# A change to a kernel

A Trainium2 kernel in raw Bass. Each change is traced through the code before it is run; then its result is given, and at the end why.

## The inputs

From the reference program:

~~~python
kernel_name = 'mk_prb_d1_jaxref_r8_32df17'
~~~

The reference program's inputs, by name, type and shape:

~~~text
L0_attn_x: float32 [8, 1024, 128]
L0_attn_W_off: float32 [128, 64]
L0_attn_b_off: float32 [64]
L0_attn_W_attn: float32 [128, 32]
L0_attn_b_attn: float32 [32]
L0_attn_W_out: float32 [128, 128]
L0_attn_b_out: float32 [128]
L0_ffn_router_w: float32 [8, 128]
L0_ffn_expert_bias: float32 [8]
L0_ffn_w1: float32 [8, 256, 128]
L0_ffn_w3: float32 [8, 256, 128]
L0_ffn_w2: float32 [8, 128, 256]
L0_ffn_sw1: float32 [2, 256, 128]
L0_ffn_sw3: float32 [2, 256, 128]
L0_ffn_sw2: float32 [2, 128, 256]
~~~

## The kernel

This version passes the check below. Parts that the changes do not touch are left out, as marked.

~~~python
from contextlib import ExitStack
import numpy as np
import concourse.bass as bass
from concourse import mybir
ALU = mybir.AluOpType
ACT = mybir.ActivationFunctionType
AX = mybir.AxisListType
F32 = mybir.dt.float32
F16 = mybir.dt.float16
I32 = mybir.dt.int32
I16 = mybir.dt.int16
U32 = mybir.dt.uint32
P = 128
BATCH, SEQ = 8, 1024
TOK = BATCH * SEQ
NT = TOK // P
BLK = 512
TPB = BLK // P
NB = TOK // BLK
TPS = SEQ // P
HEADS, POINTS = 8, 4
HP = HEADS * POINTS
E, NSH, HID = 8, 2, 256
NE = E + NSH
CHOICES = 2
PROJ = 2 * HP + E
NQ = 8
RING = 4
RUNS = [(0, 1, 8), (1, 7, 8), (1, 2, 7), (2, 6, 8), (2, 3, 6), (3, 5, 8), (3, 4, 5), (4, 5, 8), (5, 7, 8), (5, 6, 7), (6, 7, 8)]
PAIRS = [(u, v) for u, lo, hi in RUNS for v in range(lo, hi)]
NPAIR = len(PAIRS)
NEWS = [set(PAIRS[g]) - set(PAIRS[g - 1]) for g in range(1, NPAIR)]
assert len(set(PAIRS)) == NPAIR == E * (E - 1) // 2 and all(len(n) == 1 for n in NEWS)
COMER = [None] + [min(n) for n in NEWS]
EXTRAS = NPAIR - 1
TILES = NT
MAIN_STEPS = TILES // 2
XTILES = (EXTRAS + 1) // 2
STEPS = MAIN_STEPS + XTILES
SLOTS = TILES * P
ROWW = 137
CW, DEST = 128, 136
UNROLL = 8
FIELD = 3
PER_WORD = 5
HALF = 3
PER_LOAD = 5
WORDS = -(-TILES // PER_WORD)
XS = 4096.0
WS = 64.0
EPS = 1e-5
LO16, HI16 = 16, 8
GRP = 8
NG = HP // GRP
W1, W3, W2 = 0, HID, 2 * HID
WCOL = 3 * HID
UNITS = TOK // BLK * NSH * 2
ROUND = 8
PARTS = [(0, 2), (2, 5), (5, 10), (10, 16)]
PART_OF = [k for k, (lo, hi) in enumerate(PARTS) for _ in range(lo, hi)]
ROOT_AT = {1: 1, 2: 4, 3: 9}
COPY_FROM = 6
CSUM_BLOCK = 8
ATT = 4
APAIRS = NT // 2
TURNS = 4
ROWS_UNIT = 4
GAP_UNIT, SEG_UNIT, TAB_UNIT, TABLE_UNIT, LOGIT_UNIT, SIZE_UNIT = 3, 6, 10, 12, 12, 14
SPREAD_UNIT = UNITS - 4
REG_LOAD = 4
PACE_FROM, PACE = 9, 50
ADDS = 3
AHEAD, OUT_SEMS = 8, 8
EXTRA_FROM = 8
class Job:
    def __init__(self, t=None, i=None):
        self.t, self.i = t, i
        self.main = t is not None
        self.step = t // 2 if self.main else MAIN_STEPS + i
        self.turns = not self.main or t % 2 == 0
        self.experts = 2 if self.main else min(2, EXTRAS - 2 * i)
        self.cols = self.experts * HID
JOBS = ([Job(t=t) for t in range(EXTRA_FROM)] + [Job(i=i) for i in range(XTILES)]
        + [Job(t=t) for t in range(EXTRA_FROM, TILES)])
NJOB = len(JOBS)
TURN_ORDER = [job.step for job in JOBS if job.turns]
# ... lines 87 to 92 left out
FIRST_OF_TURN = [min(q for q in range(NJOB) if JOBS[q].turn == n) for n in range(STEPS)]
WRITE_AT = [min(n for n in range(AHEAD, STEPS) if FIRST_OF_TURN[n - AHEAD + 1] >= TPB * (i + 1) // ADDS + 3) for i in range(NB)]
LAST_EXTRA = max(job.place for job in JOBS if not job.main)
LAST_OF_TURN = [max(q for q in range(NJOB) if JOBS[q].turn == n) for n in range(STEPS)]
def comes_back(a):
    return max([g for g in range(a) if COMER[a] in PAIRS[g]], default=-1)
# ... lines 99 to 131 left out
def past(t, k):
    return not isinstance(t, int) or t >= k
def pipeline(eng, total, unroll, peel, parts, begin=lambda g: None):
    last = max(lag for lag, _ in parts)
    full = total // unroll
    for s in range(unroll * peel):
        if s % unroll == 0:
            begin(s // unroll)
        for lag, part in parts:
            if s >= lag:
                part((s - lag) // unroll, (s - lag) % unroll)
    if peel < full:
        with eng.Fori(peel, full) as g:
            begin(g)
            for r in range(unroll):
                for lag, part in parts:
                    part(g + (r - lag) // unroll, (r - lag) % unroll)
    for s in range(unroll * full, total + last):
        if s % unroll == 0:
            begin(s // unroll)
        for lag, part in parts:
            if s - lag < total:
                part((s - lag) // unroll, (s - lag) % unroll)
def straight(lo, hi, parts):
    for s in range(lo, hi):
        for lag, part, first, last in parts:
            if first <= s - lag < last:
                part((s - lag) // ROUND, (s - lag) % ROUND)
def rounds(eng, lo, hi, parts):
    with eng.Fori(lo, hi) as g:
        for u in range(ROUND):
            for lag, part, _, _ in parts:
                part(g + (u - lag) // ROUND, (u - lag) % ROUND)
def layer_kernel(nc, x, wall, wproj, bproj, w_out, b_out, const, out, sorted_rows, y_rows):
    with ExitStack() as ctx:
        def sb(name, shape, dt):
            return ctx.enter_context(nc.sbuf_tensor(name, shape, dt))
        def sem(name):
            return ctx.enter_context(nc.semaphore(name))
        pAB = ctx.enter_context(nc.psum_tensor("pAB", [P, 4, 512], F32))
        pA, pB = pAB[:, 0:2, :], pAB[:, 2:4, :]
        pY = ctx.enter_context(nc.psum_tensor("pY", [P, 2, 512], F32))
        pV = ctx.enter_context(nc.psum_tensor("pV", [P, 2, 512], F32))
        base = sb("base", [P, NT, P], F32)
        rows = sb("rows", [P, NT, ROWW], I32)
# ... lines 177 to 219 left out
        active = sb("active", [P, NPAIR], F32)
        slot = sb("slot", [P, NT], I32)
        first_x = sb("first_x", [P, 2 * BATCH], F32)
        tab16 = sb("tab16", [P, 2], F16)
        tab_f = sb("tab_f", [P, 2 + 2 * E], F32)
        words = sb("words", [1, 4, WORDS], I32)
        aw = sb("aw", [P, 2, TPB, NG, HI16, GRP], F32)
        aw_row = aw[:].rearrange("p s t g b h -> p (s t g b h)")
        tab_scr = aw_row[:, 2 * NT * HEADS:2 * NT * HEADS + (2 + 2 * E) * NPAIR].rearrange("p (m g) -> p m g", g=NPAIR)
        count = aw_row[:, 15 * P:16 * P]
        wmax = aw_row[:, 0:2 * NT * HEADS].rearrange("p (k t h) -> p k t h", k=2, h=HEADS)
        fl16 = [free_hi[:, NT * HP:].bitcast(F16), hot_row[:, 0:NT * HP]]
        idx = free_lo[:, NT * HP:].bitcast(I16)
        size = scratch_b.rearrange("p (t k) -> p t k", k=HP)
        whole = scratch_a.bitcast(I32).rearrange("p (t k) -> p t k", k=HP)
        signs = hot_row[:, 2 * NT * HP:3 * NT * HP].rearrange("p (t k) -> p t k", k=HP)
        offsets = proj[:, :, 0:HP]
        weight = proj[:, :, HP:2 * HP]
        proj_i16 = proj[:].bitcast(I16)
        ilo, ihi = proj_i16[:, :, 0:HP], proj_i16[:, :, HP:2 * HP]
        table = sb("table", [P, BATCH, 2, HI16 * GRP], F16)
        attn = sb("attn", [P, 2, 8], F32)
        attn_all = sb("attn_all", [P, NT], F32)
        xr = rows[:].rearrange("p (r k) w -> p r k w", k=2)
        xrT = units[:, 4:6, :].bitcast(F16).rearrange("p i c -> p (i c)").rearrange("p (r k s c) -> p r k s c", r=RING, k=2, s=2)
        xe = proj[:].bitcast(I32).rearrange("p t c -> p (t c)")[:, 0:EXTRAS * ROWW].rearrange("p (a w) -> p a w", w=ROWW)
        yt = xT[:].bitcast(F32).rearrange("p i s (t c) -> p (i s t) c", c=P)
        spread = hot_row[:, 0:TILES * 2 * E].rearrange("p (t m) -> p t m", m=2 * E)
        sides = early[:, 512:1536].rearrange("p (t k e) -> p t k e", k=2, e=E)
        share_w = early[:, 1536:1664].rearrange("p (t k) -> p t k", k=2)
        side_scr = early[:, 1664:1728].rearrange("p (r t k e) -> p r t k e", r=2, t=2, k=2)
        extra_w = early[:, 1728:1728 + NPAIR]
        small = sb("small", [P, RING, P], F32)
        vscr = small[:].rearrange("p (t r) c -> p t (r c)", t=2)
        tsel = small[:].rearrange("p r c -> p (r c)").bitcast(F16).rearrange("p (g c) -> p g c", g=BATCH * 2)
        rows16 = rows[:].bitcast(F16)
        rows32 = rows[:].bitcast(F32)
        xr16 = xr.bitcast(F16)
        xr32 = xr.bitcast(F32)
        xe16 = xe.bitcast(F16)
# ... lines 260 to 314 left out
        tsel_ready = sem("tsel_ready")
        first_done = sem("first_done")
        table_done = sem("table_done")
        table_ready = sem("table_ready")
        csum_done = sem("csum_done")
        sorted_in = sem("sorted_in")
        l1 = sem("l1")
        silu_done = sem("silu_done")
        hf_done = sem("hf_done")
        l2 = sem("l2")
        y_read = sem("y_read")
        hot_ready = sem("hot_ready")
        aw_ready = sem("aw_ready")
        hot_turned = [sem(f"hot_turned{r}") for r in range(TURNS)]
        v_done = sem("v_done")
        v_read = sem("v_read")
        attn_saved = sem("attn_saved")
# ... lines 332 to 351 left out
        def rows_landed(eng, step):
            n = TURN_ORDER.index(step)
            before = sum(1 if s < MAIN_STEPS else min(2, EXTRAS - 2 * (s - MAIN_STEPS)) for s in TURN_ORDER[n % AHEAD:n + 1:AHEAD])
            eng.wait_ge(d_in[n % AHEAD], 16 * before)
        def rows16_of(job, k):
            return xr16[:, job.step, k] if job.main else xe16[:, 2 * job.i + k]
        block = ctx.enter_context(nc.Block())
        @block.sync
        def _(sp):
            for q in range(NQ):
                sp.dma_start(base_blk[:, NB // NQ * q:NB // NQ * (q + 1), :],
                             x_blk[NB // NQ * q:NB // NQ * (q + 1)].rearrange("i p w -> p i w")).then_inc(x_in[q], 16)
                if q == NQ // 2 - 1:
                    for r in range(2):
                        sp.dma_start(wraw[:, r, 0:W2], wall[r, :, 0:W2]).then_inc(w_in[r], 16)
            for dst, src in [(wo[:], w_out), (bo_raw[:], b_out.broadcast_to([P, P]))] + [(c[k][:], const[k]) for k in const if k != "ident"]:
                sp.dma_start(dst, src).then_inc(const_in, 16)
            for r in range(2):
                sp.dma_start(second[:, :, r, :], wall[r, :, W2:WCOL].rearrange("p (h c) -> p h c", h=2)).then_inc(w2_ready, 16)
            sp.wait_ge(scratch_free, 1)
            for e in range(NSH, NE):
                sp.dma_start(second[:, :, e, :], wall[e, :, W2:WCOL].rearrange("p (h c) -> p h c", h=2)).then_inc(w2_ready, 16)
            def load_first(e):
                sp.dma_start(wraw[:, e % 2, 0:W2], wall[e, :, 0:W2]).then_inc(w_in[e % 2], 16)
            for e in range(NSH, 2 * NSH):
                sp.wait_ge(w_split, e - 1)
                load_first(e)
            for m in range(APAIRS):
                if m % 4 == 0:
                    sp.wait_ge(hot_ready, m // 4 + 1)
                if m >= TURNS:
                    sp.wait_ge(v_done, m + 1 - TURNS)
                sp.dma_start(hotT[:, m % TURNS].rearrange("p (k c) -> p k c", c=P),
                             hot[:, m // 4 % 2, 2 * (m % 4):2 * (m % 4) + 2].rearrange("p s g b h -> p (s g b h)"),
                             transpose=True).then_inc(hot_turned[m % TURNS], 16)
                if m % 4 == 3 and 2 * NSH + m // 4 < NE:
                    e = 2 * NSH + m // 4
                    sp.wait_ge(w_split, e - 1)
                    load_first(e)
            def write_block(i):
                sp.wait_ge(attn_added, i + 1)
                sp.dma_start(out_blk[i], base_blk[:, i, :]).then_inc(out_done, 16)
            def load_extra(a, landed):
                with sp.register(f"extra{a}") as tile:
                    sp.reg_load(tile, segi[0:1, 1, a:a + 1])
                    at = nc.s_assert_within(sp.snap(tile), 0, TILES - 1, skip_runtime_bounds_check_because="clamped")
                    sp.dma_start(xe[:, a - 1], sorted_tiles[bass.ds(at, 1)].rearrange("o p w -> p (o w)")).then_inc(landed, 16)
            sp.wait_ge(sorted_in, 16 * NT)
            for n, step in enumerate(TURN_ORDER):
                if n >= AHEAD:
                    sp.wait_ge(d_turn, n + 1 - AHEAD)
                if step < MAIN_STEPS:
                    sp.dma_start(xr[:, step], sorted_steps[step]).then_inc(d_in[n % AHEAD], 16)
                else:
                    if step == MAIN_STEPS:
                        sp.wait_ge(hot_ready, BATCH)
                        sp.wait_ge(aw_ready, 2 * BATCH)
                        sp.wait_ge(extras_ready, 1)
                    for a in range(2 * (step - MAIN_STEPS) + 1, min(2 * (step - MAIN_STEPS) + 2, EXTRAS) + 1):
                        load_extra(a, d_in[n % AHEAD])
                for i in range(NB):
                    if n == WRITE_AT[i]:
                        write_block(i)
            sp.wait_ge(out_done, 16 * NB)
        @block.tensor
        def _(pe):
# ... lines 418 to 472 left out
            def first_products(b, u):
                n, x, h = 8 * b + u, (u // 2) % 2, u % 2
                if past(n, 2):
                    pe.wait_ge(hf_done, n - 1)
                xi = lambda s: xT[:, bass.ds(2 * b + u // 4, 1), s, :].rearrange("p o c -> p (o c)")
                for bank, col in ((pA, W1), (pB, W3)):
                    w = slice(col + h * P, col + (h + 1) * P)
                    pe.matmul(bank[:, u % 2, :], whi[:, x, w], xi(0), start=True, stop=False)
                    pe.matmul(bank[:, u % 2, :], whi[:, x, w], xi(1), start=False, stop=False)
                    mm = pe.matmul(bank[:, u % 2, :], wlo[:, x, w], xi(0), start=False, stop=True)
                mm.then_inc(l1, 1)
# ... lines 484 to 496 left out
            def pick(g, u):
                m = ROUND * (g - ATT) + u
                pe.wait_ge(hot_turned[u % TURNS], 16 * (2 * (g - ATT) + u // TURNS + 1))
                if past(m, 2):
                    pe.wait_ge(v_read, m - 1)
                for k in range(2 * NG):
                    for s in range(2):
                        mm = pe.matmul(pV[:, u % 2, k * 64:(k + 1) * 64], hotT[:, u % TURNS, k * P:(k + 1) * P],
                                       table[:, bass.ds(2 * (g - ATT) + u // 4, 1), s, :].rearrange("p o c -> p (o c)"),
                                       start=(s == 0), stop=(s == 1))
                mm.then_inc(v_done, 1)
# ... lines 508 to 521 left out
            FIRST, SECOND = 2, 4
            FIRST_LEAD = SECOND - FIRST + 1
            loaded = []
            def load_experts(t):
                if t % (PER_WORD * PER_LOAD) == 0:
                    at = t // PER_WORD
                    _, now = nc.values_load_multi_w_load_instructions(
                        words[0:1, 0, at:min(at + PER_LOAD, WORDS)], engines=(mybir.EngineType.PE,), min_val=0,
                        max_val=2 ** (2 * FIELD * PER_WORD) - 1,
                        skip_runtime_bounds_check_because="every field is an expert")
                    loaded.extend(now)
            def expert(t, k):
                at = FIELD * (2 * (t % PER_WORD) + k)
                word = loaded[t // PER_WORD]
                return nc.s_assert_within((word >> at if at else word) % 2 ** FIELD, 0, E - 1,
                                          skip_runtime_bounds_check_because="every field is an expert")
            def first_weight(t, k, s, col):
                e = expert(t, k)
                return flat_w[:, (s * NE + NSH) * WCOL + col:][:, bass.ds(e * WCOL, P)]
            def second_weight(t, k, h):
                e = expert(t, k)
                return flat_w2[:, ((h * NE + NSH) * WCOL + W2) // 2:][:, bass.ds(e * (WCOL // 2), P)]
            def ready_expert(t, k):
                if t < TILES:
                    if k == 0:
                        load_experts(t)
                    pe.lower_val(expert(t, k) * WCOL)
            def ready_first(t, k, col):
                if t < TILES:
                    for s in range(2):
                        pe.lower_ap(first_weight(t, k, s, col), for_matmul_weights=True)
            def ready_second(t, k, h):
                if t < TILES:
                    pe.lower_ap(second_weight(t, k, h))
            def spread_sides():
                pe.wait_ge(spread_ready, 1)
                pe.wait_ge(y_read, NB)
                for b in range(2):
                    mm = pe.matmul(pY[:, b, :], c["ones"][:], spread.rearrange("p t m -> p (t m)")[:, b * BLK:(b + 1) * BLK],
                                   start=True, stop=True)
                mm.then_inc(sides_done, 1)
# ... lines 563 to 629 left out
        def _(act):
            for dst, src in [(wp_raw[:], wproj), (c["ident"][:], const["ident"]), (bp[:], bproj)]:
                act.dma_start(dst, src).then_inc(first_in, 16)
            def split_high(g, r):
                act.wait_ge(w_in[r], 16 * (g + 1))
                nc.scalar.activation(whi[:, bass.ds(2 * g + r, 1), 0:W2].rearrange("p o c -> p (o c)"),
                                     wraw[:, r, 0:W2], ACT.Copy, scale=WS).then_inc(w_split_hi, 1)
            def root(k):
                part = slice(TPB * PARTS[k][0], TPB * PARTS[k][1])
                act.wait_ge(var_ready, k + 1)
                nc.scalar.activation(st[:, 5, part], st[:, 4, part], ACT.Sqrt).then_inc(root_ready, 1)
# ... lines 641 to 643 left out
            def normalise(g, r):
                i = 4 * g + r
                act.wait_ge(scaled, PART_OF[i] + 1)
                if i >= 4:
                    act.wait_ge(rows_lo, i - 3)
                for j in range(TPB):
                    t = TPB * i + j
                    a = nc.scalar.activation(xs[:, r, j, :], base[:, t, :], ACT.Identity, bias=st[:, 1, t:t + 1],
                                             scale=st[:, 7, t:t + 1])
                a.then_inc(xs_ready, 1)
            def turned_copy(g, r):
                i = 4 * g + r
                act.wait_ge(turned, i + 1)
                for s, bank in enumerate((pA, pB) if i < COPY_FROM else (pA,)):
                    a = nc.scalar.copy(xT[:, bass.ds(i, 1), s, :].rearrange("p o c -> p (o c)"), bank[:, r % 2, :])
                a.then_inc(xt_ready, 1)
            def later_roots(g, r):
                for k, step in ROOT_AT.items():
                    if 4 * g + r == step:
                        root(k)
            def shared_high(g, r):
                i = 4 * g + r
                if i == CSUM_BLOCK:
                    act.wait_ge(const_in, 16 * n_const)
                    nc.scalar.copy(bo[:], bo_raw[:]).then_inc(wp_hi, 1)
                if i >= NB - NSH:
                    split_high(0, i - (NB - NSH))
            pipeline(act, NB, 4, 4, [(0, normalise), (1, shared_high), (2, turned_copy), (0, later_roots)])
            def exponentials(g, u):
                n = ROUND * g + u
                if n == SEG_UNIT + 1:
                    act.wait_ge(seg_done, 1)
                    nc.scalar.copy(count[0:NPAIR, :], pV[0:NPAIR, 1, P:2 * P]).then_inc(count_ready, 1)
                if n == TAB_UNIT + 1:
                    act.wait_ge(tab_done, 1)
                    nc.scalar.copy(seg_keep[:], pV[:, 1, 32:96].rearrange("p (k g) -> p k g", k=2)[:, :, 0:NPAIR]).then_inc(seg_kept, 1)
                if n == GAP_UNIT:
                    act.wait_ge(gap_ready, 1)
# ... lines 682 to 700 left out
            def silu_unit(b, u):
                n = 8 * b + u
                act.wait_ge(l1, n + 1)
                if past(n, 2):
                    act.wait_ge(hf_done, n - 1)
                nc.scalar.activation(silu[:, u % 2, :], pA[:, u % 2, :], ACT.Silu,
                                     scale=1 / (XS * WS)).then_inc(silu_done, 1)
            def routed_high(g, u):
                if u % 4 == 1:
                    split_high(g - (ATT - 1), u // 4)
            shared = [(0, silu_unit, 0, UNITS)]
            routing = shared[:1] + [(0, exponentials, 0, UNITS)] + shared[1:]
            both = shared + [(0, routed_high, ROUND * ATT, UNITS)]
            straight(0, 2 * ROUND, routing)
            rounds(act, 2, ATT, shared)
            act.wait_ge(scratch_free, 1)
            straight(ROUND * ATT, ROUND * (ATT + 1), both)
            rounds(act, ATT + 1, UNITS // ROUND, both)
            straight(UNITS, UNITS + 3, both)
            def r_xt(g, r):
# ... lines 721 to 724 left out
                if job.turn == 0:
                    act.wait_ge(v_done, APAIRS)
                if job.turn >= RING:
                    act.wait_ge(d_l1, LAST_OF_TURN[job.turn - RING] + 1)
                n = 2 if job.main else job.experts
                nc.scalar.copy(xrT[:, job.turn % RING, 0:n], pT16[:, job.turn % 2, 0:n]).then_inc(d_xt, 1)
                if job.turn == 0:
                    act.wait_ge(sides_done, 1)
                    nc.scalar.copy(sides.rearrange("p t k e -> p (t k e)"), pY[:].rearrange("p b c -> p (b c)")).then_inc(sides_ready, 1)
            def r_silu(g, r):
                q = UNROLL * g + r
                job = JOBS[q]
                act.wait_ge(d_a, q + 1)
                if q >= 2:
                    act.wait_ge(d_hf, q - 1)
                else:
                    act.wait_ge(hf_done, UNITS)
                    act.wait_ge(l2, UNITS)
                nc.scalar.activation(silu[:, q % 2, 0:job.cols], pAB[:, 2 * (q % 2), 0:job.cols], ACT.Silu,
                                     scale=1 / (XS * WS)).then_inc(d_silu, 1)
            pipeline(act, NJOB, UNROLL, NJOB // UNROLL, [(0, r_xt), (2, r_silu)])
        @block.gpsimd
        def _(pool):
            nc.gpsimd.memset(share[:], 2.0 / P).then_inc(share_set, 1)
            def rows_low(g, r):
                i = 4 * g + r
                pool.wait_ge(rows_hi, i + 1)
                pool.sem_inc(pool_go, 1)
                nc.gpsimd.tensor_tensor(rows16[:, bass.ds(TPB * i, TPB), P:2 * P], xs[:, r, :, :],
                                        rows16[:, bass.ds(TPB * i, TPB), 0:P], ALU.subtract).then_inc(rows_lo, 1)
            pipeline(pool, NB, 4, 1, [(0, rows_low)])
            pool.wait_ge(const_in, 16 * n_const)
            nc.gpsimd.tensor_copy(rows[:, :, DEST], c["dest"][:]).then_inc(meta_init, 1)
            pool.wait_ge(cw_pair, 1)
            for m, (choice, k) in enumerate(((5, 8), (4, 9))):
                nc.gpsimd.tensor_tensor(r8[:, choice], r8[:, choice], rt[:, k, :].unsqueeze(2).broadcast_to([P, NT, E]),
                                        ALU.mult).then_inc(cw_part, 1)
            pool.wait_ge(cw_part, 2)
            nc.gpsimd.tensor_tensor(rows32[:, :, CW:CW + E], r8[:, 5], r8[:, 4], ALU.add).then_inc(cw_ready, 1)
            pool.wait_ge(slot_ready, 1)
            pool.wait_ge(cw_ready, 1)
            pool.wait_ge(meta_init, 1)
            for t in range(NT):
                pool.wait_ge(hf_done, min(PACE_FROM + t * PACE // NT, UNITS))
                pool.indirect_dma_start(sorted_rows, bass.IndirectOffsetOnAxis(ap=slot[:, t:t + 1].bitcast(U32), axis=0),
                                        rows[:, t, :], None, bounds_check=SLOTS - 1).then_inc(sorted_in, 16)
            for i in range(NB):
                pool.wait_ge(l1, 4 * i + 4)
                nc.gpsimd.memset(yt[:, TPB * i:TPB * (i + 1)], 0.0).then_inc(y_cleared, 1)
            def r_send(job):
                t = job.t
                pool.wait_ge(d_y, max(job.place, LAST_EXTRA) + 1)
                if t >= OUT_SEMS:
                    pool.wait_ge(d_out[t % OUT_SEMS], 16 * (t // OUT_SEMS))
                pool.sem_inc(pool_go, 1)
                pool.indirect_dma_start(out_rows, bass.IndirectOffsetOnAxis(ap=xr[:, job.step, t % 2, DEST:DEST + 1].bitcast(U32), axis=0),
                                        yt[:, t], None, bounds_check=TOK - 1, oob_is_err=False,
                                        compute_op=ALU.add).then_inc(d_out[t % OUT_SEMS], 16)
            pool.wait_ge(out_done, 16 * NB)
            for job in JOBS:
                if job.main:
                    r_send(job)
            for t in range(TILES - OUT_SEMS, TILES):
                pool.wait_ge(d_out[t % OUT_SEMS], 16 * (t // OUT_SEMS + 1))
        @block.vector
        def _(dve):
            v = nc.vector
            steps = [0]
            def then(ins):
                steps[0] += 1
                ins.then_inc(dv, 1)
                dve.wait_ge(dv, steps[0])
            def split_low(g, r):
                row = lambda a: a[:, bass.ds(2 * g + r, 1), 0:W2].rearrange("p o c -> p (o c)")
                dve.wait_ge(w_split_hi, 2 * g + r + 1)
                v.scalar_tensor_tensor(row(wlo), wraw[:, r, 0:W2], WS, row(whi), ALU.mult, ALU.subtract).then_inc(w_split, 1)
            def block_statistics(i):
                if i % (NB // NQ) == 0:
                    dve.wait_ge(x_in[i // (NB // NQ)], 16)
                for t in range(TPB * i, TPB * (i + 1)):
                    ins = v.bn_stats(stats[:, t, :], base[:, t, :])
                ins.then_inc(stats_done, 1)
            def variances(k):
                part = slice(TPB * PARTS[k][0], TPB * PARTS[k][1])
                dve.wait_ge(stats_done, PARTS[k][1])
                of = lambda k: stats[:, part, k]
                v.tensor_tensor(st[:, 0, part], of(1), of(4), ALU.add)
                v.tensor_tensor(st[:, 2, part], of(2), of(5), ALU.add)
                then(v.tensor_tensor(st[:, 1, part], of(1), of(4), ALU.subtract))
                then(v.scalar_tensor_tensor(st[:, 3, part], st[:, 1, part], P / 4.0, st[:, 1, part], ALU.mult, ALU.mult))
                then(v.tensor_tensor(st[:, 2, part], st[:, 2, part], st[:, 3, part], ALU.add))
                v.tensor_scalar(st[:, 4, part], st[:, 2, part], 1.0 / P / (2 * XS) ** 2, EPS / (2 * XS) ** 2,
                                ALU.mult, ALU.add).then_inc(var_ready, 1)
            def scales(part):
                row = lambda k: st[:, k, TPB * PARTS[part][0]:TPB * PARTS[part][1]]
                dve.wait_ge(root_ready, part + 1)
                then(v.reciprocal(row(6), row(5)))
                then(v.tensor_tensor(row(6), row(6), row(4), ALU.mult))
                then(v.tensor_tensor(row(6), row(6), row(5), ALU.add))
                then(v.reciprocal(row(7), row(6)))
                v.scalar_tensor_tensor(row(1), row(0), -0.5, row(7), ALU.mult, ALU.mult).then_inc(scaled, 1)
# ... lines 826 to 854 left out
            def turned_low(g, r):
                i = 4 * g + r
                if i >= COPY_FROM:
                    dve.wait_ge(turned, i + 1)
                    v.tensor_copy(xT[:, i, 1, :], pB[:, r % 2, :]).then_inc(xt_low, 1)
            def rows_high(g, r):
                i = 4 * g + r
                dve.wait_ge(xs_ready, i + 1)
                v.tensor_copy(rows16[:, TPB * i:TPB * (i + 1), 0:P], xs[:, r, :, :]).then_inc(rows_hi, 1)
            def read_projections(g, r):
                i = 4 * g + r
                dve.wait_ge(proj_done, i + 1)
                v.scalar_tensor_tensor(proj[:, bass.ds(TPB * i, TPB), :],
                                       pV[:, r % 2, 0:TPB * PROJ].rearrange("p (j c) -> p j c", c=PROJ), 1 / (XS * WS),
                                       bp[:].unsqueeze(1).broadcast_to([P, TPB, PROJ]),
                                       ALU.mult, ALU.add).then_inc(proj_read, 1)
            def shared_low(g, r):
                i = 4 * g + r
                if i >= NB - NSH:
                    split_low(0, i - (NB - NSH))
            pipeline(dve, NB, 4, 4, [(0, later_parts), (0, rows_high), (2, turned_low), (4, read_projections), (2, shared_low)])
            def hf_unit(b, u):
                n = 8 * b + u
                dve.wait_ge(silu_done, n + 1)
                if past(n, 4):
                    dve.wait_ge(l2, n - 3)
                v.scalar_tensor_tensor(hbuf[:, u % 4, :], pB[:, u % 2, :], 1 / (XS * WS), silu[:, u % 2, :],
                                       ALU.mult, ALU.mult).then_inc(hf_done, 1)
            def add_shared(b, u):
                if u % 4 != 3:
                    return
                i = 2 * b + u // 4
                dve.wait_ge(l2, 4 * i + 4)
                row = base_blk[:, bass.ds(i, 1), :].rearrange("p o w -> p (o w)")
                v.scalar_tensor_tensor(row, pY[:, u // 4, :], 1.0, row, ALU.mult, ALU.add).then_inc(y_read, 1)
            shared_parts = [(0, hf_unit, 0, UNITS), (4, add_shared, 0, UNITS)]
            unit = [0]
            def shared_unit():
                straight(unit[0], unit[0] + 1, shared_parts)
                unit[0] += 1
# ... lines 895 to 898 left out
            def largest(values, eq, score, out_max, out_rank):
                then(v.tensor_reduce(out_max, values, AX.X, ALU.max))
                then(v.tensor_tensor(eq, values, wide8(out_max), ALU.is_equal))
                then(v.tensor_tensor(score, eq, from_last, ALU.mult))
                then(v.tensor_reduce(out_rank, score, AX.X, ALU.max))
# ... lines 904 to 966 left out
            idx3 = idx.rearrange("p (t k) -> p t k", k=HP)
            v.tensor_scalar(offsets, offsets, 127.5, -128.0, ALU.min, ALU.max).then_inc(clipped, 1)
            shared_unit()
            assert unit[0] >= TABLE_UNIT
            dve.wait_ge(table_done, 1)
            same = c["same_gather"][:].unsqueeze(1).broadcast_to([P, 8, HI16 * GRP])
            for k in range(2):
                ins = v.tensor_tensor(table[:, 4 * k:4 * k + 4].rearrange("p b s c -> p (b s) c"),
                                      pV[:, k, :].rearrange("p (g c) -> p g c", g=8), same, ALU.mult)
            ins.then_inc(table_ready, 1)
            shared_unit()
            assert unit[0] >= LOGIT_UNIT
# ... lines 979 to 999 left out
            def one_hot(g, u):
                batch = 2 * (g - ATT) + (u // 4 + 1)
                if u % 4 == 0 and past(batch, 2):
                    for r in range(TURNS):
                        dve.wait_ge(hot_turned[r], 16 * (batch - 1))
                src = proj_i16[:, bass.ds(TPS * batch, TPS), 0:HP].rearrange("p t (g h) -> p t g h", h=GRP)
                for k in range(LO16 // 4 * (u % 4), LO16 // 4 * (u % 4 + 1)):
                    ins = v.tensor_scalar(hot[:, (u // 4 + 1) % 2, :, :, k, :], src, float(k), None, ALU.is_equal)
                if u % 4 == 3:
                    ins.then_inc(hot_ready, 1)
            def weighted_high(g, u):
                half = (ROUND // 2) * (g - ATT) + (u // 2 + 1)
                if u % 2 == 0 and past(half, 2):
                    dve.wait_ge(v_read, 2 * half - 2)
                tiles = bass.ds(TPB * half, TPB)
                src = proj_i16[:, tiles, HP:2 * HP].rearrange("p t (g h) -> p t g h", h=GRP)
                w = proj[:, tiles, HP:2 * HP].rearrange("p t (g h) -> p t g h", h=GRP)
                for k in range(HI16 // 2 * (u % 2), HI16 // 2 * (u % 2 + 1)):
                    ins = v.scalar_tensor_tensor(aw[:, (u // 2 + 1) % 2, :, :, k, :], src, float(k), w,
                                                 ALU.is_equal, ALU.mult)
                if u % 2 == 1:
                    ins.then_inc(aw_ready, 1)
            def weigh(g, u):
                m = ROUND * (g - ATT) + u
                if u % 4 == 0 and past(m, 8):
                    dve.wait_ge(attn_saved, 2 * (g - ATT) + (u // 4 - 1))
                if u % 2 == 0:
                    dve.wait_ge(aw_ready, (ROUND // 2) * (g - ATT) + (u // 2 + 1))
                dve.wait_ge(v_done, m + 1)
                if past(m, 1):
                    dve.wait_ge(v_read, m)
                for t in range(2):
                    ins = v.tensor_tensor_reduce(vscr[:, t, :], pV[:, u % 2, t * 256:(t + 1) * 256],
                                                 aw[:, (u // 2) % 2, 2 * (u % 2) + t].rearrange("p g a h -> p (g a h)"),
                                                 1.0, 0.0, ALU.mult, ALU.add,
                                                 attn[:, u // 4, 2 * (u % 4) + t:2 * (u % 4) + t + 1])
                ins.then_inc(v_read, 1)
            def keep_sums(g, u):
                if u % 4 == 3:
                    m = ROUND * (g - ATT) + u
                    dve.wait_ge(v_read, m + 1)
                    v.tensor_copy(attn_all[:, bass.ds(ROUND * (2 * (g - ATT) + u // 4), 8)],
                                  attn[:, u // 4, :]).then_inc(attn_saved, 1)
            def routed_low(g, u):
                if u % 4 == 2:
                    split_low(g - (ATT - 1), u // 4)
            while unit[0] < ROUND * ATT - 8:
                shared_unit()
            assert unit[0] == ROUND * ATT - 8
            for n in range(8):
                shared_unit()
                one_hot(ATT - 1 + (n + 4) // ROUND, (n + 4) % ROUND)
                if n >= 4:
                    weighted_high(ATT - 1 + (n + 2) // ROUND, (n + 2) % ROUND)
            def extra_table():
                f = lambda k: seg[:, k, :]
                dve.wait_ge(seg_kept, 1)
                v.tensor_copy(segi[:, 0, :], seg_keep[:, 0, :])
                then(v.tensor_scalar(segi[:, 2, :], seg_keep[:, 0, :], TOK - 1.0, None, ALU.min))
                v.tensor_scalar(segi[:, 0, :], segi[:, 0, :], P - 1, None, ALU.bitwise_and)
                then(v.tensor_scalar(segi[:, 1, :], segi[:, 2, :], 7, None, ALU.logical_shift_right))
                then(v.tensor_copy(f(0), segi[:, 0, :]))
                then(v.tensor_tensor(f(1), f(0), seg_keep[:, 1, :], ALU.is_le))
                v.scalar_tensor_tensor(active[:], f(0), 0.0, f(1), ALU.is_gt, ALU.mult).then_inc(extras_ready, 1)
            def spread_out(g, u):
                if ROUND * g + u == SPREAD_UNIT:
                    for r in range(TURNS):
                        dve.wait_ge(hot_turned[r], 16 * (BATCH - 1))
                    v.tensor_tensor(spread, c["ident"][:, 0:TILES].unsqueeze(2).broadcast_to([P, TILES, 2 * E]),
                                    tab_f[:, 2:2 + 2 * E].unsqueeze(1).broadcast_to([P, TILES, 2 * E]),
                                    ALU.mult).then_inc(spread_ready, 1)
            def table_of_extras(g, u):
                if ROUND * g + u == UNITS - 1:
                    extra_table()
            start, end = ROUND * ATT, UNITS
            both = shared_parts[:1] + [(0, one_hot, start + 4, end - 4), (2, weigh, start, end),
                                       (1, weighted_high, start + 2, end - 2), (2, keep_sums, start, end),
                                       (0, routed_low, start, end)] + shared_parts[1:]
            straight(start, start + ROUND, both)
            rounds(dve, ATT + 1, UNITS // ROUND - 1, both)
            straight(UNITS - ROUND, UNITS + 4, both + [(0, spread_out, UNITS - ROUND, UNITS), (2, table_of_extras, UNITS - ROUND, UNITS)])
            extra_tile = {}
            def load_tiles(g, r):
                first = REG_LOAD * (UNROLL * g + r) + 1
                last = min(first + REG_LOAD, NPAIR)
                if first >= last:
                    return
                dve.wait_ge(extras_ready, 1)
                _, tiles = nc.values_load_multi_w_load_instructions(
                    segi[0:1, 1, first:last], engines=(mybir.EngineType.DVE,), min_val=0, max_val=TILES - 1,
                    skip_runtime_bounds_check_because="clamped")
                extra_tile.update(zip(range(first, last), tiles))
            def r_hf(g, r):
                q = UNROLL * g + r
                job = JOBS[q]
                dve.wait_ge(d_l1, q + 1)
                dve.wait_ge(d_silu, q + 1)
                if q >= 4:
                    dve.wait_ge(d_l2, q - 3)
                v.scalar_tensor_tensor(hbuf[:, q % 4, 0:job.cols], pAB[:, 2 * (q % 2) + 1, 0:job.cols], 1 / (XS * WS), silu[:, q % 2, 0:job.cols],
                                       ALU.mult, ALU.mult).then_inc(d_hf, 1)
            def side_products(g, r):
                job = JOBS[UNROLL * g + r]
                if job.main and job.turns:
                    rows_landed(dve, job.step)
                    if job.step == 0:
                        dve.wait_ge(sides_ready, 1)
                    if job.step >= 2:
                        dve.wait_ge(share_ready, job.step - 1)
                    v.tensor_tensor(side_scr[:, job.step % 2], xr32[:, job.step, :, CW:CW + E].unsqueeze(2).broadcast_to([P, 2, 2, E]),
                                    sides[:, 2 * job.step:2 * job.step + 2], ALU.mult).then_inc(side_parts, 1)
            def side_sums(g, r):
                job = JOBS[UNROLL * g + r]
                if job.main and job.turns:
                    dve.wait_ge(side_parts, job.step + 1)
                    v.tensor_reduce(share_w[:, 2 * job.step:2 * job.step + 2], side_scr[:, job.step % 2], AX.X, ALU.add).then_inc(share_ready, 1)
            def extra_shares(g, r):
                job = JOBS[UNROLL * g + r]
                if job.main:
                    return
                rows_landed(dve, job.step)
                for k in range(job.experts):
                    a = 2 * job.i + k + 1
                    v.tensor_tensor(extra_w[:, a:a + 1], xe32[:, a - 1, CW + COMER[a]:CW + COMER[a] + 1], active[:, a:a + 1],
                                    ALU.mult).then_inc(extra_parts, 1)
            def y_first(g, r):
# ... lines 1126 to 1130 left out
                if job.main:
# ... lines 1132 to 1134 left out
                    v.scalar_tensor_tensor(yt[:, job.t], pY[:, q % 2, 0:P], share_w[:, job.t, 0:1], yt[:, job.t],
                                           ALU.mult, ALU.add).then_inc(y_half, 1)
                else:
                    a = 2 * job.i + 1
                    dve.wait_ge(extra_parts, min(a + 1, EXTRAS))
                    dve.wait_ge(d_y, q)
                    row = yt[:, bass.ds(extra_tile[a], 1)].rearrange("p o c -> p (o c)")
                    v.scalar_tensor_tensor(row, pY[:, q % 2, 0:P], extra_w[:, a:a + 1], row, ALU.mult, ALU.add
                                           ).then_inc(y_half if job.experts == 2 else d_y, 1)
            def y_second(g, r):
                job = JOBS[UNROLL * g + r]
                q = job.place
                if job.experts < 2:
                    return
                dve.wait_ge(y_half, q + 1 if q <= LAST_EXTRA else q)
                if job.main:
                    v.scalar_tensor_tensor(yt[:, job.t], pY[:, q % 2, P:2 * P], share_w[:, job.t, 1:2], yt[:, job.t],
                                           ALU.mult, ALU.add).then_inc(d_y, 1)
                else:
                    a = 2 * job.i + 2
# ... lines 1155 to 1157 left out
            def add_attention(tile):
                row = base[:, bass.ds(tile, 1), :].rearrange("p o c -> p (o c)")
                return v.scalar_tensor_tensor(row, csum[:], attn_all[:, bass.ds(tile, 1)], row, ALU.mult, ALU.add)
            def r_attention(g, r):
                q = UNROLL * g + r
                for tile in range(ADDS * q, min(ADDS * (q + 1), NT)):
                    ins = add_attention(tile)
                    if tile % TPB == TPB - 1:
                        ins.then_inc(attn_added, 1)
            dve.wait_ge(y_read, NB)
            dve.wait_ge(attn_saved, BATCH)
            pipeline(dve, NJOB, UNROLL, NJOB // UNROLL, [(5, y_first), (0, r_attention), (0, load_tiles), (2, side_products), (5, y_second), (2, r_hf),
                                                         (3, side_sums), (2, extra_shares)])
def kernel(**inputs):
    import concourse.bacc as _bacc
    from concourse.bass_utils import run_bass_kernel_spmd as _run
    a = {k.replace("L0_attn_", "").replace("L0_ffn_", "f_"): np.asarray(v) for k, v in inputs.items()}
    wproj = np.concatenate([a["W_off"][:, 0::2], a["W_attn"], a["f_router_w"].T], axis=1)
    bproj = np.concatenate([a["b_off"][0::2], a["b_attn"], a["f_expert_bias"]])
    w1 = np.concatenate([a["f_sw1"], a["f_w1"]])
    w3 = np.concatenate([a["f_sw3"], a["f_w3"]])
    w2 = np.concatenate([a["f_sw2"], a["f_w2"]])
    by_half = w2.transpose(0, 2, 1).reshape(NE, HID // P, P, P).transpose(0, 2, 1, 3).reshape(NE, P, HID)
    wall = np.concatenate([w1.transpose(0, 2, 1), w3.transpose(0, 2, 1), by_half], axis=2)
    const = constants()
    arrays = {
        "x": a["x"], "wall": wall, "wproj": wproj, "bproj": np.broadcast_to(bproj[None, :], (P, PROJ)),
        "w_out": a["W_out"], "b_out": a["b_out"][None, :],
    }
    arrays = {k: np.ascontiguousarray(v) for k, v in arrays.items()}
    arrays |= {"c_" + k: np.ascontiguousarray(v) for k, v in const.items()}
    nc = _bacc.Bacc("TRN2", target_bir_lowering=False, num_devices=1)
    dram = {k: nc.dram_tensor("in_" + k, v.shape, mybir.dt.from_np(v.dtype), kind="ExternalInput").ap()
            for k, v in arrays.items()}
    out = nc.dram_tensor("out_dram", a["x"].shape, F32, kind="ExternalOutput").ap()
    sorted_rows = nc.dram_tensor("sorted_rows", [SLOTS, ROWW], I32, kind="Internal").ap()
    y_rows = nc.dram_tensor("y_rows", [CHOICES * TOK, P], F32, kind="Internal").ap()
    consts = {k: dram["c_" + k] for k in const}
    layer_kernel(nc, dram["x"], dram["wall"], dram["wproj"], dram["bproj"], dram["w_out"], dram["b_out"],
                 consts, out, sorted_rows, y_rows)
    got = _run(nc, [{"in_" + k: v for k, v in arrays.items()}], core_ids=[0])
    return got.results[0]["out_dram"]
~~~

## The check

Each version is built for the chip and then run in the instruction-level simulator with its race detector on. The run must end, and the outputs must be finite and agree with the reference within bounds. A version can fail by a data race, a semaphore race, a deadlock, NaN or inf, wrong values, a read of memory that it has not written, or a refusal by the build. The simulator fills memory that was never written with NaN and refuses most reads of bytes that still belong to an earlier tile. The race detector takes semaphore waits and drains, with what follows from them, as order. Queue order serves between TensorE's matmuls and transposes, except in the row-tile case below; on another engine it does not order a compute instruction's write after an earlier compute instruction's read, whatever the distance. It also counts as data races, when nothing orders them, two engines on one PSUM bank and 32-partition quadrant, reads included; two matmuls from different row tiles of one tiling mode into one bank and quadrant; and two Pool instructions in which different Q7 cores both read or both write the same 16 partitions, the cores being counted from each operand's start partition. A wait on an engine's compute instruction covers its earlier compute instructions. Most reads of SBUF or PSUM bytes last written under another tensor's name are refused, padding included.

## Change 1, to the kernel above

~~~diff
--- before.py
+++ after.py
@@ -69,6 +69,8 @@
 SPREAD_UNIT = UNITS - 4
 REG_LOAD = 4
 PACE_FROM, PACE = 9, 50
+AW_ROWS = -(-2 * TPS * HI16 * HP // ROWW)
+AW_UNIT = 27
 ADDS = 3
 AHEAD, OUT_SEMS = 8, 8
 EXTRA_FROM = 8
@@ -223,10 +225,15 @@
         tab16 = sb("tab16", [P, 2], F16)
         tab_f = sb("tab_f", [P, 2 + 2 * E], F32)
         words = sb("words", [1, 4, WORDS], I32)
-        aw = sb("aw", [P, 2, TPB, NG, HI16, GRP], F32)
-        aw_row = aw[:].rearrange("p s t g b h -> p (s t g b h)")
+        small = sb("small", [P, RING, P], F32)
+        work = sb("work", [P, 2048], F32)
+        aw_row = work[:]
         tab_scr = aw_row[:, 2 * NT * HEADS:2 * NT * HEADS + (2 + 2 * E) * NPAIR].rearrange("p (m g) -> p m g", g=NPAIR)
         count = aw_row[:, 15 * P:16 * P]
+        aw = rows[:].bitcast(F32).rearrange("p t w -> p (t w)")[:, 0:2 * TPS * HI16 * HP].rearrange(
+            "p (s t g b h) -> p s t g b h", s=2, t=TPS, g=NG, b=HI16)
+        parts = aw_row[:, 0:4 * BLK].rearrange("p (r t c) -> p r t c", r=4, t=2)
+        unread = small[:].rearrange("p r c -> p (r c)").bitcast(F16).rearrange("p (r c) -> p r c", r=4)
         wmax = aw_row[:, 0:2 * NT * HEADS].rearrange("p (k t h) -> p k t h", k=2, h=HEADS)
         fl16 = [free_hi[:, NT * HP:].bitcast(F16), hot_row[:, 0:NT * HP]]
         idx = free_lo[:, NT * HP:].bitcast(I16)
@@ -238,7 +245,6 @@
         proj_i16 = proj[:].bitcast(I16)
         ilo, ihi = proj_i16[:, :, 0:HP], proj_i16[:, :, HP:2 * HP]
         table = sb("table", [P, BATCH, 2, HI16 * GRP], F16)
-        attn = sb("attn", [P, 2, 8], F32)
         attn_all = sb("attn_all", [P, NT], F32)
         xr = rows[:].rearrange("p (r k) w -> p r k w", k=2)
         xrT = units[:, 4:6, :].bitcast(F16).rearrange("p i c -> p (i c)").rearrange("p (r k s c) -> p r k s c", r=RING, k=2, s=2)
@@ -249,8 +255,6 @@
         share_w = early[:, 1536:1664].rearrange("p (t k) -> p t k", k=2)
         side_scr = early[:, 1664:1728].rearrange("p (r t k e) -> p r t k e", r=2, t=2, k=2)
         extra_w = early[:, 1728:1728 + NPAIR]
-        small = sb("small", [P, RING, P], F32)
-        vscr = small[:].rearrange("p (t r) c -> p t (r c)", t=2)
         tsel = small[:].rearrange("p r c -> p (r c)").bitcast(F16).rearrange("p (g c) -> p g c", g=BATCH * 2)
         rows16 = rows[:].bitcast(F16)
         rows32 = rows[:].bitcast(F32)
@@ -318,6 +322,7 @@
         table_ready = sem("table_ready")
         csum_done = sem("csum_done")
         sorted_in = sem("sorted_in")
+        first_sorted = sem("first_sorted")
         l1 = sem("l1")
         silu_done = sem("silu_done")
         hf_done = sem("hf_done")
@@ -396,7 +401,8 @@
                     sp.reg_load(tile, segi[0:1, 1, a:a + 1])
                     at = nc.s_assert_within(sp.snap(tile), 0, TILES - 1, skip_runtime_bounds_check_because="clamped")
                     sp.dma_start(xe[:, a - 1], sorted_tiles[bass.ds(at, 1)].rearrange("o p w -> p (o w)")).then_inc(landed, 16)
-            sp.wait_ge(sorted_in, 16 * NT)
+            sp.wait_ge(first_sorted, 16 * AW_ROWS)
+            sp.wait_ge(sorted_in, 16 * (NT - AW_ROWS))
             for n, step in enumerate(TURN_ORDER):
                 if n >= AHEAD:
                     sp.wait_ge(d_turn, n + 1 - AHEAD)
@@ -405,7 +411,7 @@
                 else:
                     if step == MAIN_STEPS:
                         sp.wait_ge(hot_ready, BATCH)
-                        sp.wait_ge(aw_ready, 2 * BATCH)
+                        sp.wait_ge(aw_ready, BATCH)
                         sp.wait_ge(extras_ready, 1)
                     for a in range(2 * (step - MAIN_STEPS) + 1, min(2 * (step - MAIN_STEPS) + 2, EXTRAS) + 1):
                         load_extra(a, d_in[n % AHEAD])
@@ -705,12 +711,21 @@
                     act.wait_ge(hf_done, n - 1)
                 nc.scalar.activation(silu[:, u % 2, :], pA[:, u % 2, :], ACT.Silu,
                                      scale=1 / (XS * WS)).then_inc(silu_done, 1)
+            def sums(g, u):
+                m = ROUND * (g - ATT) + u
+                act.wait_ge(v_read, m + 1)
+                if past(m, 2):
+                    act.wait_ge(attn_saved, m - 1)
+                for t in range(2):
+                    a = nc.scalar.activation(unread[:, 2 * (u % 2) + t, :], parts[:, u % 2, t, :], ACT.Copy,
+                                             accum_out=attn_all[:, bass.ds(2 * m + t, 1)])
+                a.then_inc(attn_saved, 1)
             def routed_high(g, u):
                 if u % 4 == 1:
                     split_high(g - (ATT - 1), u // 4)
             shared = [(0, silu_unit, 0, UNITS)]
             routing = shared[:1] + [(0, exponentials, 0, UNITS)] + shared[1:]
-            both = shared + [(0, routed_high, ROUND * ATT, UNITS)]
+            both = shared + [(3, sums, ROUND * ATT, UNITS), (0, routed_high, ROUND * ATT, UNITS)]
             straight(0, 2 * ROUND, routing)
             rounds(act, 2, ATT, shared)
             act.wait_ge(scratch_free, 1)
@@ -765,9 +780,12 @@
             pool.wait_ge(cw_ready, 1)
             pool.wait_ge(meta_init, 1)
             for t in range(NT):
-                pool.wait_ge(hf_done, min(PACE_FROM + t * PACE // NT, UNITS))
+                if t < AW_ROWS:
+                    pool.wait_ge(hf_done, PACE_FROM + t * (AW_UNIT - PACE_FROM) // AW_ROWS)
+                else:
+                    pool.wait_ge(hf_done, AW_UNIT + (t - AW_ROWS) * (PACE_FROM + PACE - AW_UNIT) // (NT - AW_ROWS))
                 pool.indirect_dma_start(sorted_rows, bass.IndirectOffsetOnAxis(ap=slot[:, t:t + 1].bitcast(U32), axis=0),
-                                        rows[:, t, :], None, bounds_check=SLOTS - 1).then_inc(sorted_in, 16)
+                                        rows[:, t, :], None, bounds_check=SLOTS - 1).then_inc(first_sorted if t < AW_ROWS else sorted_in, 16)
             for i in range(NB):
                 pool.wait_ge(l1, 4 * i + 4)
                 nc.gpsimd.memset(yt[:, TPB * i:TPB * (i + 1)], 0.0).then_inc(y_cleared, 1)
@@ -1008,38 +1026,29 @@
                 if u % 4 == 3:
                     ins.then_inc(hot_ready, 1)
             def weighted_high(g, u):
-                half = (ROUND // 2) * (g - ATT) + (u // 2 + 1)
-                if u % 2 == 0 and past(half, 2):
-                    dve.wait_ge(v_read, 2 * half - 2)
-                tiles = bass.ds(TPB * half, TPB)
+                batch, quarter = 2 * (g - ATT) + (u + 2) // 4, (u + 2) % 4
+                if quarter == 0:
+                    if past(batch, 2):
+                        dve.wait_ge(v_read, 4 * (batch - 1))
+                    else:
+                        dve.wait_ge(first_sorted, 16 * AW_ROWS)
+                tiles = bass.ds(TPS * batch, TPS)
                 src = proj_i16[:, tiles, HP:2 * HP].rearrange("p t (g h) -> p t g h", h=GRP)
                 w = proj[:, tiles, HP:2 * HP].rearrange("p t (g h) -> p t g h", h=GRP)
-                for k in range(HI16 // 2 * (u % 2), HI16 // 2 * (u % 2 + 1)):
-                    ins = v.scalar_tensor_tensor(aw[:, (u // 2 + 1) % 2, :, :, k, :], src, float(k), w,
-                                                 ALU.is_equal, ALU.mult)
-                if u % 2 == 1:
+                for k in range(HI16 // 4 * quarter, HI16 // 4 * (quarter + 1)):
+                    ins = v.scalar_tensor_tensor(aw[:, (u + 2) // 4 % 2, :, :, k, :], src, float(k), w, ALU.is_equal, ALU.mult)
+                if quarter == 3:
                     ins.then_inc(aw_ready, 1)
             def weigh(g, u):
                 m = ROUND * (g - ATT) + u
-                if u % 4 == 0 and past(m, 8):
-                    dve.wait_ge(attn_saved, 2 * (g - ATT) + (u // 4 - 1))
-                if u % 2 == 0:
-                    dve.wait_ge(aw_ready, (ROUND // 2) * (g - ATT) + (u // 2 + 1))
+                if past(m, 2):
+                    dve.wait_ge(attn_saved, m - 1)
+                if u % 4 == 0:
+                    dve.wait_ge(aw_ready, 2 * (g - ATT) + (u // 4 + 1))
                 dve.wait_ge(v_done, m + 1)
-                if past(m, 1):
-                    dve.wait_ge(v_read, m)
-                for t in range(2):
-                    ins = v.tensor_tensor_reduce(vscr[:, t, :], pV[:, u % 2, t * 256:(t + 1) * 256],
-                                                 aw[:, (u // 2) % 2, 2 * (u % 2) + t].rearrange("p g a h -> p (g a h)"),
-                                                 1.0, 0.0, ALU.mult, ALU.add,
-                                                 attn[:, u // 4, 2 * (u % 4) + t:2 * (u % 4) + t + 1])
-                ins.then_inc(v_read, 1)
-            def keep_sums(g, u):
-                if u % 4 == 3:
-                    m = ROUND * (g - ATT) + u
-                    dve.wait_ge(v_read, m + 1)
-                    v.tensor_copy(attn_all[:, bass.ds(ROUND * (2 * (g - ATT) + u // 4), 8)],
-                                  attn[:, u // 4, :]).then_inc(attn_saved, 1)
+                v.tensor_tensor(parts[:, u % 2].rearrange("p t c -> p (t c)"), pV[:, u % 2, :],
+                                aw[:, u // 4, 2 * (u % 4):2 * (u % 4) + 2].rearrange("p t g a h -> p (t g a h)"),
+                                ALU.mult).then_inc(v_read, 1)
             def routed_low(g, u):
                 if u % 4 == 2:
                     split_low(g - (ATT - 1), u // 4)
@@ -1049,8 +1058,8 @@
             for n in range(8):
                 shared_unit()
                 one_hot(ATT - 1 + (n + 4) // ROUND, (n + 4) % ROUND)
-                if n >= 4:
-                    weighted_high(ATT - 1 + (n + 2) // ROUND, (n + 2) % ROUND)
+                if n >= 6:
+                    weighted_high(ATT - 1, n)
             def extra_table():
                 f = lambda k: seg[:, k, :]
                 dve.wait_ge(seg_kept, 1)
@@ -1073,7 +1082,7 @@
                     extra_table()
             start, end = ROUND * ATT, UNITS
             both = shared_parts[:1] + [(0, one_hot, start + 4, end - 4), (2, weigh, start, end),
-                                       (1, weighted_high, start + 2, end - 2), (2, keep_sums, start, end),
+                                       (0, weighted_high, start, end - 2),
                                        (0, routed_low, start, end)] + shared_parts[1:]
             straight(start, start + ROUND, both)
             rounds(dve, ATT + 1, UNITS // ROUND - 1, both)
@@ -1165,7 +1174,7 @@
                     if tile % TPB == TPB - 1:
                         ins.then_inc(attn_added, 1)
             dve.wait_ge(y_read, NB)
-            dve.wait_ge(attn_saved, BATCH)
+            dve.wait_ge(attn_saved, APAIRS)
             pipeline(dve, NJOB, UNROLL, NJOB // UNROLL, [(5, y_first), (0, r_attention), (0, load_tiles), (2, side_products), (5, y_second), (2, r_hf),
                                                          (3, side_sums), (2, extra_shares)])
 def kernel(**inputs):
~~~

### Trace

1. The hunks, in order.
- Constants: AW_ROWS = ceil(2·8·8·32 / 137) = ceil(4096/137) = 30, and AW_UNIT = 27.
- Buffers: `aw` becomes a view of `rows`, floats 0..4095 of each partition. `work` [P,2048] carries `aw_row`, `tab_scr`, `count`, `wmax` and the new `parts`. `unread` is an F16 view of `small`; `attn` and `vscr` go.
- Semaphores: `first_sorted` takes the scatters t < 30, `sorted_in` the other 34. SP waits on both, and its `aw_ready` wait becomes BATCH.
- ACT gains `sums` at lag 3, which writes `attn_all` and increments `attn_saved`.
- Pool repaces its scatters.
- DVE: `weighted_high` works by batch in quarters, `weigh` is one `tensor_tensor` into `parts`, and `keep_sums` goes. The final `attn_saved` wait becomes 32.

2. Space and shapes. The old `aw` was 2·4·4·8·8 = 2048 floats and `work` is also 2048, so nothing grows. `rows` has 64·137 = 8768 floats, so 4096 fit. `parts` uses [P,4,2,256], with r = 0 and 1 in use. `unread` has 4·256 = 1024 F16, exactly the 512 floats of `small`. `parts[:, u%2]` flattened has 512 elements, matching one bank of `pV` and two tiles of `aw`. The `tensor_tensor` has one PSUM input and one SBUF input, within the one-PSUM-input rule for VectorE.

3. Are old contents of `work` still needed when `parts` starts? `tab_scr` ends at 1024 + 18·28 = 1528; `count` is 1920..2047. The first `weigh` is at step 34, behind `dve.wait_ge(v_done, m + 1)`. The `count` copy is made by ACT at unit SEG_UNIT+1 = 7. Its readers are in left-out lines, but if PE reads it before its first `pick`, the `v_done` wait covers that. The same chain guards `small`, whose `tsel` use precedes the table and the picks. Nothing printed contradicts this.

4. Does the first write of `aw` meet a scatter still reading `rows`? Pool releases t = 29 at hf_done ≥ 9 + 29·18//30 = 26. DVE calls `weighted_high(ATT - 1, 6)` after unit 30, giving batch -2+2 = 0, quarter 0, and waits `first_sorted` 480. All 30 scatters are released by hf 26, so there is no cycle. The 30 rows hold 4110 floats, more than 4096, and the full count means every DMA has finished. The sole increments on that semaphore are these 30. Closed.

5. Batch schedule. Batch 0 has quarters at n = 6, 7 and steps 32, 33; `weigh` m = 0 runs at step 34. Batch 1: g=4,u=2 gives (4//4) = 1, quarter 0, steps 34..37, slot 1, weighed at 38..41. Batch 2 begins at step 38 and waits v_read 4, met by m = 3 at step 37. Batch 6 is g=6,u=6: 4+2 = 6, steps 54..57. Batch 7 is steps 58..61 and waits v_read 24, met at step 57. Its last trip, end-2, is step 61. `weigh` waits `aw_ready` batch+1, and eight increments occur, matching SP's BATCH.

6. `parts` and `sums`. `weigh` m waits attn_saved m-1, which covers sums 0..m-2, the previous reader of the same half. ACT `sums` m waits v_read m+1 and attn_saved m-1 before it rewrites the same `unread` half. At step s ACT sums m = s-35, needing DVE step s-1; DVE's m = s-34 needs sums s-36, ACT step s-1. No cycle. The last sum is m = 31 at ACT step 66, inside `UNITS + 3`. The final wait of 32 agrees with APAIRS. The Trainium skill states that ACTIVATE can give an accumulator output summed along the free dimension in fp32, so the replacement sum is expressible.

7. `rows` has another later user: `xr = rows[:].rearrange("p (r k) w -> p r k w", k=2)`. SP fills it with `sp.dma_start(xr[:, step], sorted_steps[step])`. Before the first such load, are all reads of `aw` over? The printed guards are `first_sorted` 480 and `sorted_in` 16·34. The next guards, `hot_ready`, `aw_ready` and `extras_ready`, stand inside `if step == MAIN_STEPS`. JOBS starts with t = 0..7, so TURN_ORDER begins 0, 1, 2, 3, then 32. Hence loads n = 0..3 have no such guard, and `n >= AHEAD` (8) does not apply.

8. Which bytes? Steps 0..3 write rows 0..7, floats 0..1095. Slot 0 of `aw` is floats 0..2047, and each tile takes 256. Batch 6 is in slot 0, with m = 24 reading floats 0..511, m = 25 floats 512..1023, and m = 26 floats 1024..1535. Those overlap the four loads.

9. When does SP pass? The last scatter, t = 63, waits hf_done ≥ 27 + 33·32//34 = 58, given by hf units 0..57. That orders the load after what DVE had completed before hf unit 57's instruction. `weigh` m = 24 is at step 26+32 = 58, m = 25 at 59, m = 26 at 60, all later in DVE's stream. No wait on `v_read`, `attn_saved` or `d_turn` links those reads to SP's first four loads. In the other direction DVE waits on `d_in` only in the routed phase. Even the last quarter of batch 6, written at step 57 after that step's hf, is unordered with the loads; it writes k = 6, 7 of each tile, inside rows 0..7.

10. Could completion of the scatter supply the order through another chain? Its Pool waits are on `hf_done`, 58 at most, and its reads are of rows 30..63 and `slot`. Nothing there depends on v_read 25..27. The earlier form kept `aw` in a separate tensor, so these loads overlapped only scattered rows; the new placement needs an order that the lines do not contain.

11. Do later loads collide too? Steps 4 onward follow the extras in TURN_ORDER. `extras_ready` is incremented at DVE step 65 (lag 2 from 63), after `weigh` m = 31 in the same list, so slot 1 at floats 2048..4095 is safe. Only loads of steps 0..3 are exposed.

12. Weighing. The scratch moves, the ACT sums and the scatter hand-over trace cleanly. The fault is `xr[:, 0..3]` landing over `aw` slot 0 while DVE still writes or reads batch 6. Lack of order is independent of timing, so a detector should report it before any comparison of values; actual corruption is also possible. A data race is forecast.

Verdict before the run: it fails with a data race (chance of passing: 4 in 100).

### Result

The version failed with a data race.

~~~text
RaceCondition: Single-core race (core 0)
WRITE(rows) without proper synchronization with prior op READ(rows) which is DVE instruction #514, but this WRITE is only synchronized with DVE instructions through #509. The current op is SDMA packets on HWDGE queue of SP (qSPDynamicHW) engines 0,1,2,3,4,5,6,7,8,9,10,11,12,13,14,15 (#77 on engine 0).
Prior Instruction I-16131 : DVE TensorTensor wait:S[v_done]>=27 out=[dt.float32@work_set:[[2048, 128], [1, 512]]] in=[dt.float32@pV_set:[[1024, 128], [1, 512]], dt.float32@rows_set+1024:[[8768, 128], [1, 512]]] op=AluOpType.mult  update:S[v_read]++1
Current Instruction I-176 :  SP DMACopy out=[dt.int32@rows_set+822:[[8768, 128], [137, 2], [1, 137]]] in=[dt.int32@sorted_rows_set+105216:[[137, 128], [17536, 2], [1, 137]]] queue=qSPDynamicHW mode=Copy oob_is_err=True cce_op=AluOpType.bypass single_packet=False ant_dge_precooked=True  update:S[d_in3]+=16
~~~

## Trying a fix

Steps 7 to 9 of the trace already found it. The message's `v_done` 27 and `rows_set+1024` are `weigh` m = 26; its `rows_set+822` and `d_in3` are SP's load of step 3. SP reaches DVE #509, the read is #514. SP must wait on `v_read`.

~~~diff
--- before.py
+++ after.py
@@ -404,4 +404,5 @@
             sp.wait_ge(first_sorted, 16 * AW_ROWS)
             sp.wait_ge(sorted_in, 16 * (NT - AW_ROWS))
+            sp.wait_ge(v_read, APAIRS)
             for n, step in enumerate(TURN_ORDER):
                 if n >= AHEAD:
~~~

The count of 32 in `v_read` covers every `weigh` and, through DVE's earlier instructions, every write of `aw`, so all loads into `xr` follow them. No deadlock appears: SP has by then issued all transposes and weight loads, and DVE waits on `d_in` only in the routed phase. The remaining risk is a fault the race hid, in left-out users of `work` or `small`, or in the new ACT sums. Chance of passing: 86 in 100.

The patched version passed the check.

The pass confirms that `sp.wait_ge(v_read, APAIRS)` closes the race without a deadlock; the patched version was not run on a chip. It is a real order, though more than needed: 27 before the step 3 load would do. It gives up the overlap of the loads of steps 0..2 with `weigh` 26..31, and of the step 3 load with `weigh` 27..31. The new placement of `aw` and the ACT sums stay. No run tested any hunk of the change alone.

## Why change 1 failed

The deciding rule, that a DMA overwriting bytes must be ordered after their last read, comes from the check's message. Before the change `aw` had its own tensor, so the early loads into `xr` could not touch it. The Trainium skill's overview says engines synchronise only through semaphores and calls unsynchronised access a real hazard, so a chip is exposed too; whether it corrupts there is not run.

The trace in hindsight. Steps 7 to 9 decided it: early loads over `aw` slot 0, with m = 26 among the exposed reads. Step 7's "The printed guards are `first_sorted` 480 and `sorted_in` 16·34" is incomplete: the transpose loop's `hot_ready` and `v_done` waits also stand before the first load. So its "have no such guard" is false for `hot_ready`, which that loop already waits for up to 8, that is BATCH. Step 9 is false in "No wait on `v_read`, `attn_saved` or `d_turn` links those reads": for m = 24 and 25, SP's `v_done` ≥ 28 covers the `pick` m = 27, which first waits `v_read` ≥ 26. Its "unordered with the loads" for batch 6's last quarter is false, since those writes precede `weigh` 24. Its "inside rows 0..7" is false too: those writes reach float 2047, and rows 0..7 end at 1095. Step 11's "Only loads of steps 0..3 are exposed" should name step 3 alone; steps 0..2 end at float 821, below m = 26's first float, 1024. Step 12's "still writes or reads batch 6" is false for the writes, and its `xr[:, 0..3]` should be the step 3 load alone. Step 3 rested on left-out lines; the failing run, stopping at the first race, does not settle it, though the patched version keeps that placement and passes.

To carry over. When a scratch array moves into a tensor that later DMA loads reuse, compare each early load's byte range with the array's last reads and writes, and follow the loading queue's semaphore waits transitively to find exactly which of them they cover.
